# A change to a kernel

A Trainium2 kernel in raw Bass. Each change is traced through the code before it is run; then its result is given, and at the end why.

## The kernel

This version passes the check below. Parts that the changes do not touch are left out, as marked.

~~~python
from contextlib import ExitStack
import numpy as np
import concourse.bass as bass
from concourse import mybir
F32 = mybir.dt.float32
F32R = mybir.dt.float32r
I32 = mybir.dt.int32
U32 = mybir.dt.uint32
ALU = mybir.AluOpType
ACT = mybir.ActivationFunctionType
AXX = mybir.AxisListType.X
B, S, D = 16, 256, 512
# ... lines 13 to 16 left out
NH = 16
# ... lines 18 to 24 left out
        self.sem, self.by, self.n, self.at, self.dry, self.end = sem, by, 0, {}, True, 0
# ... lines 26 to 53 left out
    def wait_ge(self, sem, value):
        if value > self.got.get(id(sem), 0):
            self.eng.wait_ge(sem, value)
            self.got[id(sem)] = value
# ... lines 58 to 63 left out
def front_memory(nc, ctx, m):
# ... lines 65 to 91 left out
    m.xt = c("xt", [128, 4, 512])
    m.cr = c("cr", [128, 2, 512])
    m.ct = c("ct", [128, 3, 4, 128])
# ... lines 95 to 165 left out
def attention_memory(nc, ctx, m):
# ... lines 167 to 182 left out
    m.xt = t("xt", [128, 2, 512])
    m.cT = t("cT", [128, 4, 256])
# ... lines 185 to 199 left out
    m.xo = t("xo", [128, 2, 512])
# ... lines 201 to 205 left out
    m.mah = t("mah", [128, NH, 128], F32R)
    m.mal = t("mal", [128, NH, 128], F32R)
    m.mb = t("mb", [128, NH, 128], F32R)
# ... lines 209 to 211 left out
    m.voh = t("voh", [128, NH, 512], F32R)
    m.vol = t("vol", [128, NH, 512], F32R)
# ... lines 214 to 240 left out
    m.ring = (m.xo[:, :, :].rearrange("p a b -> p (a b)"), m.fac[:, :], *early)
# ... lines 242 to 276 left out
        G, k = divmod(n, NB)
# ... lines 278 to 303 left out
def sync_front(sp, w, K):
    d, m, PE, AC, VE, GP, Q = K.d, K.c, K.PE, K.AC, K.VE, K.GP, K.Q
    left = list(range(0, TILES * 512, 512))
    xsz = d["xs"].rearrange("(p r) l -> p (r l)", p=128)
    def load(h):
        s = h % 2
        w.wait_ge(*Q[f"o{h % 4}"]["out", h - 4])
        w.wait_ge(*AC["xb", h - 4])
        sp.dma_start(m.xt[:, h % 4, :], d["x"][:, 8 * h:8 * h + 8, :]).then_inc(*Q[f"x{h % 4}"]("x", h))
        w.wait_ge(*VE["sx", h - 2])
        sp.dma_start(m.cr[:, s, :], d["ctx"][:, 8 * h:8 * h + 8, :]).then_inc(*Q[f"r{s}"]("cr", h))
        w.wait_ge(*VE["z", 8 * (h - 3) + 7])
        w.wait_ge(*GP["kv", 8 * (h - 3) + 7])
        sp.dma_start(m.ct[:, h % 3, :, :], d["ctxh"][h]).then_inc(*Q[f"c{h % 3}"]("ct", h))
        w.wait_ge(*PE["y", 8 * (h - 3) + 7])
        sp.dma_start(m.t[:, h % 3, :], d["kt"][h]).then_inc(*Q[f"t{h % 3}"]("t", h))
# ... lines 320 to 324 left out
    def store_x1(h):
        w.wait_ge(*VE["out2", h])
        sp.dma_start(d["x1"][:, 8 * h:8 * h + 8, :], m.xt[:, h % 4, :]).then_inc(*Q[f"o{h % 4}"]("out", h))
# ... lines 328 to 342 left out
    def fill(what):
        n = FILLS.index(what)
        s = n % RING
        if n >= RING:
            was = FILLS[n - RING]
            if was[0] in ("turn", "both", "tok"):
                w.wait_ge(*PE["tx", was])
# ... lines 350 to 358 left out
    def load_x1(i):
        w.wait_ge(*Q[f"o{i % 4}"]["out", i])
        w.wait_ge(*Q[f"a{i % 2}"]["xa", i - 2])
        sp.dma_start(m.xr[:, i % 2, :], d["x1"][:, 8 * i:8 * i + 8, :]).then_inc(*Q[f"q{i % 2}"]("xr", i))
    load(0)
    sp.dma_start(m.skip[:, :], d["skipt"]).then_inc(*Q["sk"]("skip"))
    load(1)
    for n, (to, of) in enumerate(((m.gw[:, :, :], "gw"), (m.b1s[:, :], "sb1"), (m.rb, "rb1"), (m.ob[:, :, :], "f0b2"))):
        sp.dma_start(to, d[of]).then_inc(*Q["cc"]("c", n))
    for h in range(NHC):
        for u in range(2):
            for lb in range(4):
                if u == 0 and lb == 2 and h + 2 < NHC:
                    load(h + 2)
# ... lines 373 to 388 left out
        G, k = divmod(n, NB)
# ... lines 390 to 408 left out
    def load_tile(j):
        w.wait_ge(*VE["xt", j - 4])
        for i in range(4):
            to, of = m.xg[32 * i:32 * i + 32, j % 4, :], xsv[j][:, 128 * i:128 * i + 128]
            sp.dma_start(to.rearrange("t (c f) -> t c f", c=4), of.rearrange("(c t) f -> t c f", c=4)).then_inc(*Q[f"l{j % 4}"]("l", j, i))
# ... lines 414 to 416 left out
    w.wait_ge(*PE["tx", ("tok", 0)])
# ... lines 418 to 425 left out
def tensor_front(pe, w, K):
    m, PE, AC, VE, GP, Q = K.c, K.PE, K.AC, K.VE, K.GP, K.Q
# ... lines 428 to 484 left out
    def turn_shared(i):
# ... lines 486 to 491 left out
        t.then_inc(*PE("tx", what))
# ... lines 493 to 568 left out
    def by_token():
# ... lines 570 to 575 left out
        t.then_inc(*PE("tx", what))
    for n in range(STEPS + 2):
        G, k = divmod(n, NB)
# ... lines 579 to 647 left out
def scalar_front(ac, w, K):
    m, PE, AC, VE, GP, Q = K.c, K.PE, K.AC, K.VE, K.GP, K.Q
# ... lines 650 to 656 left out
    def mean(h):
# ... lines 658 to 663 left out
        ac.activation(m.xn[:, s, :], m.xt[:, h % 4, :], ACT.Copy, scale=-1.0 / D, accum_out=m.ag[:, s, 0:1]).then_inc(*AC("mean", h))
    def spread(h):
        s = h % 2
        w.wait_ge(*AC["mean", h])
        ac.activation(m.xn[:, s, :], m.xt[:, h % 4, :], ACT.Square, bias=m.ag[:, s, 0:1], accum_out=m.ag[:, s, 1:2]).then_inc(*AC("ba", h))
# ... lines 669 to 674 left out
    def mean_rows(i):
# ... lines 676 to 680 left out
        ac.activation(m.xb[:, s, :], m.xt[:, i % 4, :], ACT.Copy, scale=-1.0 / D, accum_out=m.ag0[:, s, 0:1]).then_inc(*AC("mean0", i))
    def spread_rows(i):
        s = i % 2
        w.wait_ge(*AC["mean0", i])
        ac.activation(m.xb[:, s, :], m.xt[:, i % 4, :], ACT.Square, bias=m.ag0[:, s, 0:1], accum_out=m.ag0[:, s, 1:2]).then_inc(*AC("ba0", i))
# ... lines 686 to 691 left out
    def norm(h):
# ... lines 693 to 696 left out
        ac.activation(m.xn[:, s, :], m.xt[:, h % 4, :], ACT.Identity, scale=m.rs[:, s, :], bias=m.nm[:, s, :]).then_inc(*AC("xn", h))
# ... lines 698 to 724 left out
    def norm_rows(i):
# ... lines 726 to 729 left out
        ac.activation(m.xb[:, s, :], m.xt[:, i % 4, :], ACT.Identity, scale=m.rs0[:, s, :], bias=m.nm0[:, s, :]).then_inc(*AC("xb", i))
# ... lines 731 to 734 left out
    def shared_rows(i):
        G, t = i // 2, i % 2
        w.wait_ge(*PE["tx", row(i)])
# ... lines 738 to 795 left out
    def expert_hi(j):
# ... lines 797 to 806 left out
        to, c = (m.w1, j) if j < 16 else (m.w2, j - 16)
        copy(to[0][:, 512 * c:512 * c + 512], m.stg[:, i % 2, :]).then_inc(*AC("wh", i))
    for n in range(STEPS + 2):
        G, k = divmod(n, NB)
# ... lines 811 to 835 left out
    def tile_rows(j):
        w.wait_ge(*VE["xt", j])
# ... lines 838 to 871 left out
def vector_front(ve, w, K):
    m, PE, AC, VE, GP, Q = K.c, K.PE, K.AC, K.VE, K.GP, K.Q
    idx, gat = K.idx, K.gat
    B8 = [128, 8, 8]
    def stats(h):
# ... lines 877 to 879 left out
        ve.bn_stats(m.st[:, s, :], m.xt[:, h % 4, :]).then_inc(*VE("bs", h))
# ... lines 881 to 908 left out
    def gather_i(h, u, lb, between):
# ... lines 910 to 912 left out
        ic = m.ct[:, h % 3, lb, 64 * u:64 * u + 64].rearrange("p (b i) -> p b i", i=8).unsqueeze(2).to_broadcast([128, 8, 8, 8])
# ... lines 914 to 923 left out
    def finish(h):
        w.wait_ge(*PE["pr", h])
        w.wait_ge(*GP["sk", h])
        ve.tensor_tensor(m.xt[:, h % 4, :], m.sk[:, h % 2, :], m.PR[:, :], ALU.add).then_inc(*VE("out2", h))
    def stats_rows(i):
# ... lines 929 to 931 left out
        ve.bn_stats(m.st0[:, s, :], m.xt[:, i % 4, :]).then_inc(*VE("bs0", i))
# ... lines 933 to 943 left out
        L, X, I = m.lg[:, s, t, :], m.mx[:, s, t, :], m.ix[:, s, t, :]
# ... lines 945 to 951 left out
        X, I, S_ = m.mx[:, s, :, :], m.ix[:, s, :, :], m.sm[:, s, :, :]
# ... lines 953 to 973 left out
        G, t = i // 2, i % 2
# ... lines 975 to 1017 left out
    def add_rows(i):
        x = m.xr[:, i % 2, :]
        w.wait_ge(*(PE["o2", 2 * i + 1] if i % 2 else PE["o", i]))
        w.wait_ge(*Q[f"q{i % 2}"]["xr", i])
        ve.tensor_tensor(x, x, m.Y[2 * (i // 2 % 2) + i % 2][:, :], ALU.add).then_inc(*VE("add", i))
# ... lines 1023 to 1060 left out
    def by_token():
        v = m.PV[:, 0:128].rearrange("p (a q i) -> p a q i", a=2, q=2)
        w.wait_ge(*PE["tx", ("tok", 0)])
        ve.tensor_copy(idx.rearrange("p i q -> p q i"), v[:, 0, :, :]).then_inc(*VE("itok"))
        ve.tensor_copy(gat.rearrange("p i q -> p q i"), v[:, 1, :, :]).then_inc(*VE("gtok"))
    def expert_lo(j):
        i = j + 8
        to, c = (m.w1, j) if j < 16 else (m.w2, j - 16)
        w.wait_ge(*AC["wh", i])
        ve.tensor_tensor(to[1][:, 512 * c:512 * c + 512], m.stg[:, i % 2, :], f32(to[0][:, 512 * c:512 * c + 512]), ALU.subtract).then_inc(*VE("wl", i))
    for n in range(STEPS + 2):
        G, k = divmod(n, NB)
        if n >= 2 and (n - 2) % NB == NB - 1:
            add_rows(2 * ((n - 2) // NB))
            add_rows(2 * ((n - 2) // NB) + 1)
# ... lines 1076 to 1101 left out
    def tile_turn(j):
# ... lines 1103 to 1105 left out
        ve.transpose(m.xq2[:, j % 2, :, :].rearrange("p k (c t) -> p c k t", c=4),
                     m.xg[:, j % 4, :].rearrange("p (c k f) -> p c k f", c=4, k=4)).then_inc(*VE("xt", j))
# ... lines 1108 to 1132 left out
def gpsimd_front(gp, w, K):
    d, m, PE, AC, VE, GP, Q = K.d, K.c, K.PE, K.AC, K.VE, K.GP, K.Q
# ... lines 1135 to 1147 left out
    def residual(h):
        s = h % 2
        w.wait_ge(*VE["sx", h])
        w.wait_ge(*Q[f"x{h % 4}"]["x", h])
        gp.tensor_tensor(m.sk[:, s, :], m.sk[:, s, :], m.xt[:, h % 4, :], ALU.add).then_inc(*GP("sk", h))
    def product(h, u, mb):
# ... lines 1154 to 1156 left out
        ic = m.ct[:, h % 3, mb, 64 * u:64 * u + 64].rearrange("p (b j) -> p b j", j=8).unsqueeze(3).to_broadcast([128, 8, 8, 8])
        o = m.kf[:, u, mb, :].rearrange("p (b j i) -> p b j i", i=8, j=8)
        w.wait_ge(*AC["vt", h])
        w.wait_ge(*Q[f"c{h % 3}"]["ct", h])
# ... lines 1161 to 1177 left out
    gp.affine_select(out=ident, in_=ident, compare_op=ALU.not_equal, fill=1.0, base=0, pattern=[[-1, 128]], channel_multiplier=1).then_inc(*GP("ident"))
# ... lines 1179 to 1182 left out
    gp.affine_select(out=v3, in_=v3, compare_op=ALU.is_ge, fill=0.0, base=0, pattern=[[-8, 16], [0, 8]], channel_multiplier=1).then_inc(*GP("ob1"))
    w.wait_ge(*GP["ob1"])
    gp.affine_select(out=v3, in_=v3, compare_op=ALU.is_ge, fill=0.0, base=7, pattern=[[8, 16], [0, 8]], channel_multiplier=-1).then_inc(*GP("ones"))
# ... lines 1186 to 1188 left out
    gp.affine_select(out=m.trif, in_=m.onef, compare_op=ALU.is_gt, fill=0.0, base=0, pattern=[[1, 128]], channel_multiplier=-1).then_inc(*GP("trif"))
    gp.iota(m.iota, pattern=[[1, 8]], base=0, channel_multiplier=0, allow_small_or_imprecise_dtypes=True).then_inc(*GP("iota"))
    gp.iota(m.pidx, pattern=[[0, 1]], base=0, channel_multiplier=1, allow_small_or_imprecise_dtypes=True).then_inc(*GP("pidx"))
    gp.iota(m.step, pattern=[[128, TILES]], base=0, channel_multiplier=0, allow_small_or_imprecise_dtypes=True).then_inc(*GP("step"))
# ... lines 1193 to 1199 left out
    for h in range(NHC):
        more = h < LAST
        for u in range(2):
            for lb in range(4):
# ... lines 1204 to 1217 left out
                if u == 1 and lb == 2 and h == 0:
                    residual(0)
                if u == 1 and lb == 2 and more:
                    residual(h + 1)
# ... lines 1222 to 1231 left out
    def store_rows(i):
        w.wait_ge(*VE["add", i])
        gp.dma_start(d["xa"][:, 8 * i:8 * i + 8, :], m.xr[:, i % 2, :]).then_inc(*Q[f"a{i % 2}"]("xa", i))
    for n in range(STEPS + 2):
        G, k = divmod(n, NB)
# ... lines 1237 to 1245 left out
    def tile_bias(j):
        w.wait_ge(*VE["xt", j])
# ... lines 1248 to 1251 left out
        gp.indirect_dma_start(out=m.yt[:, j % 8, :], out_offset=None, in_=d["eb"],
                              in_offset=bass.IndirectOffsetOnAxis(ap=m.en[:, j:j + 1], axis=0)).then_inc(*Q[f"v{j % 8}"]("yb", j))
# ... lines 1254 to 1259 left out
TOTAL = B * NH
# ... lines 1261 to 1265 left out
def rows_whole(m):
    return m.xo[:, :, :].rearrange("p a (k c) -> p (a k) c", c=256)
def misc_order():
# ... lines 1269 to 1279 left out
    for N in range(TOTAL):
        b, h = divmod(N, NH)
        Q, r = divmod(N, 4)
# ... lines 1283 to 1290 left out
        if N + EARLY < NH:
# ... lines 1292 to 1306 left out
    return h % 5 if h < EARLY else h % 2
def ring_prior(h):
    prior = [x for x in range(h) if ring_place(x) == ring_place(h)]
    return prior[-1] if prior else None
def gather_rows(m, b, t):
    flat = m.xT[:, :, :].rearrange("p a b -> p (a b)")
    if b == 0 and t == 1:
        return m.r1[:, 0:2, :].rearrange("p a b -> p (a b)"), m.r2[:, :, :].rearrange("p a b -> p (a b)"), 2
    return flat[:, 0:512], flat[:, 512:1024], 0
def normed(m, b, t):
    return m.xt[:, t, :] if b else (m.r1, m.r2)[t][:, 0:2, :].rearrange("p a b -> p (a b)")
def every_other_head(qr, q4, z, half):
    return qr[half, q4 % 2, :, :].rearrange("p (i z) c -> p z i c", z=2)[:, z, :, :]
def turned_rows_of(ap, c):
    return ap.rearrange("(t u c) l -> u c t l", t=2, c=4)[:, c, :, :]
def kept(b):
    return "tx2" if b < 2 else "tx3"
def halves_of(ap):
    return ap.rearrange("(t p) l -> p t l", t=2)
def sync_attention(sp, w, K):
    d, m, P, A, V, G, Q = K.d, K.t, K.P, K.A, K.V, K.G, K.Q
    def factors(h):
        prior = ring_prior(h)
        if prior is not None:
            w.wait_ge(*P["f", prior])
        sp.dma_start(m.ring[ring_place(h)], d["fac"][h]).then_inc(*Q[f"tm{ring_place(h)}"]("fl", h))
    def keep(b):
# ... lines 1334 to 1352 stand in the diff
            w.wait_ge(*P["f", NH - 2])
            w.wait_ge(*A["wdqh"])
# ... lines 1355 to 1362 stand in the diff
            sp.dma_start(turned_rows_of(d["x3"][b], c), m.xo[32 * c:32 * c + 32, :, :]).then_inc(*Q["to"]("out", b, c))
    def probabilities(N):
        w.wait_ge(*A["nm", 2 * N + 1])
        w.wait_ge(*V["pt", N - 4])
        sp.dma_start(d["fp"][N % 4].rearrange("(i p f) -> p i f", i=4, f=128),
                     m.pr[:, N % 2, :, :, :, :].rearrange("p i k t f -> p i (k t f)")).then_inc(*Q[f"ps{N % 2}"]("ps", N))
        w.wait_ge(*Q[f"ps{N % 2}"]["ps", N])
        w.wait_ge(*V["pt", N - 2])
        sp.dma_start(m.pq[:, N % 2, :], d["fp"][N % 4].rearrange("(p l) -> p l", p=128)).then_inc(*Q[f"pl{N % 2}"]("pl", N))
    w.wait_ge(*K.PE["o2", STEPS - 1])
    w.wait_ge(*K.AC["hf", STEPS - 1])
# ... lines 1374 to 1385 stand in the diff
    w.wait_ge(*K.PE["m1", TILES - 1])
    for h in range(2, 4):
        factors(h)
    sp.dma_start(m.wqr[:, 0, :], d["wqra"]).then_inc(*Q["tw0"]("ra"))
    factors(4)
    w.wait_ge(*K.VE["y2", TILES - 1])
# ... lines 1392 to 1414 stand in the diff
            factors(N + EARLY + 2)
        if N == 3:
            keep(1)
        if N < TOTAL:
            probabilities(N)
        if N == TOTAL - 8:
            sync_dense_begin(sp, w, K)
        if N == TOTAL - 6:
            w.wait_ge(*G["rsum", TOTAL // 2 - 1])
            dense_fetch(sp, w, K, 0)
        if N in (TOTAL - 3, TOTAL - 1):
            dense_fetch(sp, w, K, (N - TOTAL + 5) // 2)
def tensor_attention(pe, w, K):
    m, P, A, V, G, Q = K.t, K.P, K.A, K.V, K.G, K.Q
    ident = K.ident
    def take(*user):
        n = MISC_AT[user]
        if n == 0:
            w.wait_ge(*K.VE["gtok"])
        elif n == 1:
            w.wait_ge(*K.VE["xl1", NT - 1])
        elif n == 2:
            w.wait_ge(*K.AC["hc", TILES - 1])
        else:
            w.wait_ge(*emptied(K, MISC[n - 3]))
        return m.MISC[n % 3]
    def turn(b, t):
        w.wait_ge(*V["xn", b, t])
        M = take("turn", b, t)
        x = normed(m, b, t)
        for k in range(4):
# ... lines 1446 to 1452 stand in the diff
            i = pe.matmul(M[:, 0:256], m.wkc[:, k, :], m.cT[:, k, :], start=k == 0, stop=k == 3)
        i.then_inc(*P("keys", b))
    def values(b):
        w.wait_ge(*A["kc", b])
        M = take("values", b)
        for kb in range(2):
            i = pe.transpose(M[:, 128 * kb:128 * kb + 128], m.kc[:, 128 * kb:128 * kb + 128], ident)
        i.then_inc(*P("kvp", b))
    def krope(b):
        s = b % 2
        w.wait_ge(*A["wkh"])
        w.wait_ge(*V["wkl"])
        w.wait_ge(*A["kh", b])
        w.wait_ge(*V["kl", b])
        M = take("krope", b)
        for z in range(2):
            o = M[:, 256 * z:256 * z + 256]
            pe.matmul(o, m.wkh[:, z, :], m.kch[:, s, :], start=True, stop=False)
            pe.matmul(o, m.wkl[:, z, :], m.kch[:, s, :], start=False, stop=False)
            i = pe.matmul(o, m.wkh[:, z, :], m.kcl[:, s, :], start=False, stop=True)
        i.then_inc(*P("krp", b))
    def qcomp(b):
        w.wait_ge(*A["xT", b, 1])
        w.wait_ge(*Q["tc2"]["cw", 2])
        if b >= PARTS:
            w.wait_ge(*A["wdqh"])
# ... lines 1479 to 1527 left out
    def scores(N):
        b, h = divmod(N, NH)
# ... lines 1530 to 1543 left out
    def av(N):
        s = N // NH % 2
        o = m.PO[N % 2][:, 0:256]
        w.wait_ge(*G["ptl", N])
        w.wait_ge(*V["vl", N // NH])
        w.wait_ge(*V["vw", 4])
        w.wait_ge(*V["otl", N - 2])
        for kb in range(2):
            pe.matmul(o, m.kvh[:, s, kb, :], m.pth[:, N % 2, kb, :], start=kb == 0, stop=False)
            pe.matmul(o, m.kvl[:, s, kb, :], m.pth[:, N % 2, kb, :], start=False, stop=False)
            i = pe.matmul(o, m.kvh[:, s, kb, :], m.ptl[:, N % 2, kb, :], start=False, stop=kb == 1)
        i.then_inc(*P("av", N))
    def vo(N):
        b, h = divmod(N, NH)
        w.wait_ge(*V["otl", N])
        w.wait_ge(*V["vw", h])
        for t in range(2):
            tt = slice(128 * t, 128 * t + 128)
            o = m.PU[t][:, :]
            if h == 0:
                w.wait_ge(*V["add", 2 * (b - 1) + t])
            pe.matmul(o, m.oth[:, N % 2, tt], m.voh[:, h, :], start=h == 0, stop=False)
            pe.matmul(o, m.otl[:, N % 2, tt], m.voh[:, h, :], start=False, stop=False)
            i = pe.matmul(o, m.oth[:, N % 2, tt], m.vol[:, h, :], start=False, stop=h == NH - 1)
            i.then_inc(*P("vo", N, t))
    def weights(h):
        F = m.ring[ring_place(h)]
        w.wait_ge(*Q[f"tm{ring_place(h)}"]["fl", h])
        M = m.T if h == 4 else take("wa", h)
        pe.matmul(M[:, 0:128], F[:, 0:128], F[:, 256:384], start=True, stop=True)
        pe.matmul(M[:, 128:256], F[:, 128:256], F[:, 256:384], start=True, stop=True).then_inc(*P("wa", h))
        M = m.PU[1] if h == 4 else take("wv", h)
        pe.matmul(M[:, :], F[:, 384:512], F[:, 512:1024], start=True, stop=True).then_inc(*P("f", h))
    keys(0)
    values(0)
    for h in range(4):
        weights(h)
    krope(0)
    w.wait_ge(*K.VE["y2", TILES - 1])
    weights(4)
    keep_busy(pe, m.PU[0], ident, 20)
    turn(0, 0)
    keep_busy(pe, m.PU[0], ident, 5)
    turn(0, 1)
    weights(5)
    qcomp(0)
    keys(1)
    qrot(0, 0)
    qrot(0, 1)
    qabs(0)
    weights(6)
# ... lines 1595 to 1601 stand in the diff
            scores(N)
            if r == 3 and 4 * (q4 + 2) < TOTAL:
# ... lines 1604 to 1611 stand in the diff
            if h == (3 if b else 2):
                values(b + 1)
            if h == (7 if b else 3):
                krope(b + 1)
            if h in ((6, 7) if b else (5, 6)):
                turn(b + 1, h - (6 if b else 5))
            if h == 9:
# ... lines 1619 to 1629 stand in the diff
        if N == TOTAL - 1:
            dense_turn(pe, w, K, 0)
            dense_turn(pe, w, K, 1)
        if N == TOTAL:
            dense_turn(pe, w, K, 2)
            dense_turn(pe, w, K, 3)
def scalar_attention(ac, w, K):
    m, P, A, V, G, Q = K.t, K.P, K.A, K.V, K.G, K.Q
    def copy(out, in_):
        return ac.activation(out, in_, ACT.Copy)
    def psum(*user):
        return m.MISC[MISC_AT[user] % 3]
    def turned(b, t):
        w.wait_ge(*P["pmx", 2 * b + t])
        w.wait_ge(*P["qcp", b - 1])
        copy((m.xT if b < PARTS else m.xTh)[:, :, 128 * t:128 * t + 128], psum("turn", b, t)[:, :].rearrange("p (k c) -> p k c", k=4)).then_inc(*A("xT", b, t))
        if b >= PARTS:
            w.wait_ge(*Q["to"]["out", b - 2, 3])
            w.wait_ge(*V["wdql"])
            w.wait_ge(*A["wdqh"])
            copy(rows_whole(m)[:, :, 128 * t:128 * t + 128], psum("turn", b, t)[:, :].rearrange("p (k c) -> p k c", k=4)).then_inc(*A("xf", b, t))
    def keys(b):
        M = psum("keys", b)[:, 0:256]
        w.wait_ge(*P["keys", b])
        w.wait_ge(*P["krp", b - 1])
        w.wait_ge(*P["kvp", b - 1])
        w.wait_ge(*V["krl", b - 1])
        copy(m.kc[:, :].rearrange("p (k i f) -> p i k f", k=2, i=4), M.rearrange("p (i k f) -> p i k f", i=4, k=2)).then_inc(*A("kc", b))
        w.wait_ge(*P["sp", NH * (b - 1) - 1])
        copy(m.kch[:, b % 2, :], M).then_inc(*A("kh", b))
    def values(b):
        w.wait_ge(*P["kvp", b])
        w.wait_ge(*P["av", NH * (b - 1) - 1])
# ... lines 1663 to 1691 left out
    def pturn(N):
        w.wait_ge(*V["pt", N])
        copy(m.pth[:, N % 2, :, :], m.ptq[:, N % 2, :, :]).then_inc(*A("pth", N))
    def av(N):
        w.wait_ge(*P["av", N])
        w.wait_ge(*P["vo", N - 2, 1])
        copy(m.oth[:, N % 2, :], m.PO[N % 2][:, 0:256]).then_inc(*A("oth", N))
    def rope_weights_a():
        w.wait_ge(*Q["tw0"]["ra"])
        copy(m.wra[:, :], m.wqr[:, 0, :]).then_inc(*A("wrah"))
    def rope_weights_b():
        w.wait_ge(*Q["tw1"]["rb"])
        copy(m.wrb[:, :], m.wqr[:, 1, :]).then_inc(*A("wrh"))
    def weights(h):
        M = m.T if h == 4 else psum("wa", h)
        w.wait_ge(*P["wa", h])
        copy(m.mah[:, h, :], M[:, 0:128]).then_inc(*A("mah", h))
        copy(m.mb[:, h, :], M[:, 128:256]).then_inc(*A("mwh", h))
        w.wait_ge(*P["f", h])
        copy(m.voh[:, h, :], (m.PU[1] if h == 4 else psum("wv", h))[:, :]).then_inc(*A("voh", h))
    w.wait_ge(*K.PE["m2", TILES - 1])
    w.wait_ge(*Q["tc"]["c", 3])
    copy(m.wkh[:, :, :], m.wkr[:, :, :]).then_inc(*A("wkh"))
    keys(0)
    values(0)
    rope_weights_a()
    for h in range(5):
        weights(h)
    w.wait_ge(*K.VE["y2", TILES - 1])
    for j in range(TILES - 8, TILES):
        w.wait_ge(*Q[f"y{j % 8}"]["ys", j])
    turned(0, 0)
    turned(0, 1)
    weights(5)
    rope_weights_b()
    qcomp(0)
    keys(1)
    qabs(0)
    weights(6)
    qturn(0)
    weights(7)
# ... lines 1733 to 1746 stand in the diff
            if h == (3 if b else 2):
                values(b + 1)
            if h in ((6, 7) if b else (5, 6)):
                turned(b + 1, h - (6 if b else 5))
            if b == 0 and h == 10:
                w.wait_ge(*P["f", NH - 1])
                w.wait_ge(*P["qcp", 1])
                copy(m.xTl[:, :, :], m.wdq[:, :, :]).then_inc(*A("wdqt"))
            if b == 0 and h == 12:
                w.wait_ge(*V["wdql"])
                copy(m.wdqh[:, :, :], f32(m.xTl[:, :, :])).then_inc(*A("wdqh"))
            if h == 9:
                qcomp(b + 1)
        if N < TOTAL and r == 2 and 4 * (q4 + 1) < TOTAL:
            qturn(q4 + 1)
        if N + EARLY < NH:
# ... lines 1763 to 1770 stand in the diff
            dense_first_hi(ac, w, K, 0)
            dense_first_hi(ac, w, K, 1)
        if N == TOTAL:
            dense_first_hi(ac, w, K, 2)
            dense_first_hi(ac, w, K, 3)
def vector_attention(ve, w, K):
    m, P, A, V, G, Q = K.t, K.P, K.A, K.V, K.G, K.Q
    gat = K.gat
    def psum(*user):
        return m.MISC[MISC_AT[user] % 3]
# ... lines 1781 to 1787 stand in the diff
            ve.scalar_tensor_tensor(out=x, in0=y[k], scalar=gat[:, 2 * b + t, k:k + 1], in1=x,
                                    op0=ALU.mult, op1=ALU.add).then_inc(*V("mix" if k else "mix0", b, t))
    def stats(b, t):
        w.wait_ge(*(G if b else V)["mix", b, t])
        w.wait_ge(*V["xn", b - 1, t])
        ve.bn_stats(m.st[:, t, :], m.xt[:, t, :]).then_inc(*V("bs", b, t))
        w.wait_ge(*V["bs", b, t])
        ve.bn_aggr(m.ag[:, t, :], m.st[:, t, :]).then_inc(*V("ba", b, t))
        w.wait_ge(*V["ba", b, t])
        ve.tensor_scalar(m.rs[:, t, :], m.ag[:, t, 1:2], EPS, None, ALU.add).then_inc(*V("var", b, t))
    def norm(b, t):
        w.wait_ge(*G["rs", b, t])
        if b:
            w.wait_ge(*Q[kept(b)]["x2", b])
        else:
            w.wait_ge(*V["mix", 0, 1])
        ve.tensor_scalar(normed(m, b, t), m.xt[:, t, :], m.ag[:, t, 0:1], m.rs[:, t, :], ALU.subtract, ALU.mult).then_inc(*V("xn", b, t))
    def mask(b):
        w.wait_ge(*Q["tsg"]["sg", b])
        if b > 1:
            w.wait_ge(*V["mk", b - 1, 1])
        else:
            w.wait_ge(*G["mk", 0, 1])
        w.wait_ge(*V["kr3", b])
        ve.tensor_copy(m.sgf[:, 0:2], m.sgi[:, :]).then_inc(*V("sgf", b))
        w.wait_ge(*V["sgf", b])
        ve.tensor_scalar(m.sgf[:, 2:4], m.sgf[:, 0:2], 8.0, None, ALU.subtract).then_inc(*V("sgl", b))
        w.wait_ge(*V["sgl", b])
        w.wait_ge(*G["iota"])
        w.wait_ge(*V["am", (b - 1) * NH - 1, 1])
# ... lines 1818 to 1832 left out
    def krope(b):
# ... lines 1834 to 1848 left out
        w.wait_ge(*P["sp", NH * (b - 1) - 1])
# ... lines 1850 to 1857 left out
    def qrot(q4, t):
# ... lines 1859 to 1865 left out
        w.wait_ge(*Q["tc2"]["cw", 2])
# ... lines 1867 to 1882 left out
    def maxima(N):
        b = N // NH
# ... lines 1885 to 1896 left out
    def pturn(N):
        w.wait_ge(*Q[f"pl{N % 2}"]["pl", N])
        w.wait_ge(*P["av", N - 2])
        ve.transpose(m.ptq[:, N % 2, :, :].rearrange("p k q -> p (k q)").rearrange("p (k c t) -> p c k t", k=4, c=4),
                     m.pq[:, N % 2, :].rearrange("p (c k f) -> p c k f", c=4, k=4)).then_inc(*V("pt", N))
    def av(N):
        w.wait_ge(*A["oth", N])
        ve.tensor_tensor(m.otl[:, N % 2, :], m.PO[N % 2][:, 0:256], f32(m.oth[:, N % 2, :]), ALU.subtract).then_inc(*V("otl", N))
    def add_rows(b):
        w.wait_ge(*Q["txo"]["xo", b, 3])
        for t in range(2):
            w.wait_ge(*P["vo", NH * b + NH - 1, t])
            ve.tensor_tensor(m.xo[:, t, :], m.xo[:, t, :], m.PU[t][:, :], ALU.add).then_inc(*V("add", 2 * b + t))
# ... lines 1910 to 1924 left out
    for h in range(4):
        weights(h)
    w.wait_ge(*K.AC["h2", TILES - 1])
    for j in range(TILES - 8, TILES):
        w.wait_ge(*Q[f"y{j % 8}"]["ys", j])
    mix(0, 0)
    stats(0, 0)
    mix(0, 1)
    norm(0, 0)
    stats(0, 1)
    norm(0, 1)
    krope(0)
    weights(4)
    weights(5)
    rope_weights()
    qcomp(0)
    keys(1)
    qrot(0, 0)
    qrot(0, 1)
    qabs(0)
    weights(6)
    qturn(0)
    qrot(1, 0)
    weights(7)
    for N in range(TOTAL + 6):
        b, h = divmod(N, NH)
# ... lines 1951 to 1970 stand in the diff
                stats(b + 1, 0)
            if h == late + 1:
                norm(b + 1, 0)
                stats(b + 1, 1)
            if h == late + 2:
                norm(b + 1, 1)
            if h == (9 if b else 7):
                mask(b + 1)
            if b and h == 2:
                keys(b + 1)
            if h == (3 if b else 2):
                values(b + 1)
            if h == (7 if b else 3):
                krope(b + 1)
            if b == 0 and h == 11:
                w.wait_ge(*A["wdqt"])
                ve.tensor_tensor(m.wdql[:, :, :], m.wdq[:, :, :], f32(m.xTl[:, :, :]), ALU.subtract).then_inc(*V("wdql"))
            if h == 9:
                qcomp(b + 1)
        if N < TOTAL:
            if r == 2 and 4 * (q4 + 1) < TOTAL:
                qturn(q4 + 1)
        if N + EARLY < NH:
            weights(N + EARLY)
        if N == TOTAL - 7:
            dense_stats(ve, w, K, 0)
# ... lines 1997 to 2009 left out
            dense_first_lo(ve, w, K, 0)
            dense_first_lo(ve, w, K, 1)
        if N == TOTAL:
            dense_first_lo(ve, w, K, 2)
            dense_first_lo(ve, w, K, 3)
def rope_weights_lo(gp, w, K):
    m = K.t
    w.wait_ge(*K.A["wrah"])
    gp.tensor_tensor(m.wrl[:, :], m.wqr[:, 0, :], f32(m.wra[:, :]), ALU.subtract).then_inc(*K.G("wra"))
def gpsimd_attention(gp, w, K):
    d, m, P, A, V, G, Q = K.d, K.t, K.P, K.A, K.V, K.G, K.Q
    idx, gat = K.idx, K.gat
    def gather(b, t):
        y = gather_rows(m, b, t)
        w.wait_ge(*P["qcp", b - 1])
        if b == 1 and t == 0:
            w.wait_ge(*V["mix", 0, 0])
            w.wait_ge(*A["xT", 0, 1])
        if b and t:
            w.wait_ge(*G["mix", b, 0])
        for k in range(2):
            gp.indirect_dma_start(out=y[k], out_offset=None, in_=d["ys"],
                                  in_offset=bass.IndirectOffsetOnAxis(ap=idx[:, 2 * b + t, k:k + 1], axis=0)).then_inc(*Q[f"tyg{y[2] + k}"]("yg", 2 * b + t, k))
    def mix(b, t, ks=(0, 1)):
        y = gather_rows(m, b, t)
        x = m.xt[:, t, :]
# ... lines 2036 to 2042 stand in the diff
        w.wait_ge(*V["var", b, t])
        gp.tensor_tensor(m.rs[:, t, :], m.rs[:, t, :], K.mhalf, ALU.pow).then_inc(*G("rs", b, t))
    def mask():
        w.wait_ge(*Q["tsg"]["sg", 0])
        w.wait_ge(*V["xn", 0, 1])
        gp.tensor_copy(m.sgf[:, 0:2], m.sgi[:, :]).then_inc(*G("sgf", 0))
        w.wait_ge(*G["sgf", 0])
        gp.tensor_scalar(m.sgf[:, 2:4], m.sgf[:, 0:2], 8.0, None, ALU.subtract).then_inc(*G("sgl", 0))
        w.wait_ge(*V["kr3", 0])
        w.wait_ge(*G["sgl", 0])
        w.wait_ge(*G["iota"])
        for t in range(2):
            M = m.mk[:, 0, t, :]
            if t:
                w.wait_ge(*G["mk", 0, 0])
            gp.tensor_scalar(m.mt[:, :], m.iota, m.sgf[:, t:t + 1], NEG, ALU.is_gt, ALU.mult).then_inc(*G("mka", 0, t))
            gp.tensor_scalar(M, m.iota, m.sgf[:, 2 + t:3 + t], NEG, ALU.is_lt, ALU.mult).then_inc(*G("mkb", 0, t))
            w.wait_ge(*G["mkb", 0, t])
            gp.tensor_tensor(M, M, m.mt[:, :], ALU.add).then_inc(*G("mk", 0, t))
    def rotate(n):
        u = n % 2
        w.wait_ge(*V["r2", n])
        gp.tensor_tensor(m.r1[:, n % 4, :], m.r1[:, n % 4, :], m.r2[:, u, :], ALU.add).then_inc(*G("rsum", n))
    def turned(b, t):
        c = slice(128 * t, 128 * t + 128)
        w.wait_ge(*A["xf", b, t])
        gp.tensor_tensor(m.xTl[:, :, c], rows_whole(m)[:, :, c], f32(m.xTh[:, :, c]), ALU.subtract).then_inc(*G("xl", b, t))
    def keep(b):
        w.wait_ge(*G["mix", b, 0])
        w.wait_ge(*G["mix", b, 1])
        gp.dma_start(halves_of(d["x2"][b]), m.xt[:, :, :]).then_inc(*Q["tx3"]("x2", b))
    def pturn(N):
        w.wait_ge(*A["pth", N])
        gp.tensor_tensor(m.ptl[:, N % 2, :, :], m.ptq[:, N % 2, :, :], f32(m.pth[:, N % 2, :, :]), ALU.subtract).then_inc(*G("ptl", N))
    w.wait_ge(*K.PE["m2", TILES - 1])
    w.wait_ge(*K.AC["h2", TILES - 1])
    w.wait_ge(*K.VE["y2", TILES - 1])
    w.wait_ge(*K.VE["gtok"])
    for j in range(TILES - 8, TILES):
        w.wait_ge(*Q[f"y{j % 8}"]["ys", j])
    gather(0, 0)
    gather(0, 1)
    gp.iota(m.iota, pattern=[[1, 256]], base=0, channel_multiplier=0, allow_small_or_imprecise_dtypes=True).then_inc(*G("iota"))
    power(0, 0)
    power(0, 1)
    mask()
    rotate(0)
    rotate(1)
    gather(1, 0)
    rotate(2)
    mix(1, 0)
    rotate(3)
    gather(1, 1)
    mix(1, 1)
# ... lines 2097 to 2104 stand in the diff
            if h == 11:
                mix(b + 2, 0, (0,))
            if h == 12:
                mix(b + 2, 0, (1,))
                gather(b + 2, 1)
            if h == 13:
                mix(b + 2, 1, (0,))
            if h == 14:
                mix(b + 2, 1, (1,))
                keep(b + 2)
        if b + 1 < B:
            if h == (0 if b else 3):
# ... lines 2117 to 2127 stand in the diff
            dense_power(gp, w, K, 0)
        if N == TOTAL - 5:
            dense_power(gp, w, K, 1)
        if N == TOTAL - 3:
# ... lines 2132 to 2139 stand in the diff
    return K.G if k < 3 else K.V
def dense_fetch(sp, w, K, k):
    m, A, Q = K.g, K.A, K.Q
    for j, src in enumerate((K.d["f1w1"][k], K.d["f1w2"][k])):
        i = 2 * k + j
        w.wait_ge(*A["dwh", i - 2])
        w.wait_ge(*low_parts(K, k - 1)["dwl", i - 2])
        sp.dma_start(m.stg[:, j, :], src).then_inc(*Q[f"gw{j}"]("dw", i))
def dense_weights_hi(ac, w, K, k):
    m = K.g
    for j in range(2):
        i = 2 * k + j
        w.wait_ge(*K.Q[f"gw{j}"]["dw", i])
        ac.activation(m.W[:, k, 2 * j, :], m.stg[:, j, :], ACT.Copy).then_inc(*K.A("dwh", i))
def dense_weights_lo(e, w, K, k, done):
    m = K.g
    for j in range(2):
        i = 2 * k + j
        w.wait_ge(*K.A["dwh", i])
        e.tensor_tensor(m.W[:, k, 2 * j + 1, :], m.stg[:, j, :], f32(m.W[:, k, 2 * j, :]), ALU.subtract).then_inc(*done("dwl", i))
def dense_stats(ve, w, K, i):
    m, V, Q = K.g, K.V, K.Q
    G, t, s = i // 4, i % 4, i % 2
    if G:
        w.wait_ge(*Q[f"gx{G % 2}"]["dx", G])
    else:
        w.wait_ge(*Q[f"gs{i}"]["dx0", i])
# ... lines 2167 to 2178 left out
    G, t, s = i // 4, i % 4, i % 2
# ... lines 2180 to 2229 left out
def sync_dense_begin(sp, w, K):
    m, P, V, Q = K.g, K.P, K.V, K.Q
    w.wait_ge(*Q["to"]["out", 1, 3])
# ... lines 2233 to 2238 left out
def sync_dense(sp, w, K):
    m, P, A, V, G, Q = K.g, K.P, K.A, K.V, K.G, K.Q
    def load(g):
        for i in range(4 * (g - 2), 4 * (g - 2) + 4):
            w.wait_ge(*Q[f"go{i % 8}"]["dout", i])
        sp.dma_start(m.xts[g % 2][:, :, :], K.d["x3g"][g]).then_inc(*Q[f"gx{g % 2}"]("dx", g))
# ... lines 2245 to 2247 left out
    for n in range(DSTEPS + 2):
# ... lines 2249 to 2251 left out
        if n == 0:
            w.wait_ge(*P["vo", TOTAL - 1, 1])
            w.wait_ge(*V["add", 2 * B - 1])
            w.wait_ge(*Q["to"]["out", B - 1, 3])
            sp.dma_start(m.b2s[:, :], K.d["f1b2"]).then_inc(*Q["gb1"]("b2"))
            load(1)
        if n >= 2 and (n - 2) % BLOCKS == BLOCKS - 1 and (n - 2) // BLOCKS + 2 < GROUPS:
            load((n - 2) // BLOCKS + 2)
# ... lines 2260 to 2267 left out
    m, P, A, V, G = K.g, K.P, K.A, K.V, K.G
# ... lines 2269 to 2282 left out
    m, P, A, V, G = K.g, K.P, K.A, K.V, K.G
# ... lines 2284 to 2304 left out
def scalar_dense(ac, w, K):
    m, P, A, V, Q = K.g, K.P, K.A, K.V, K.Q
    w.wait_ge(*P["vo", TOTAL - 1, 1])
# ... lines 2308 to 2317 left out
def vector_dense(ve, w, K):
    m, P, A, V, G = K.g, K.P, K.A, K.V, K.G
    w.wait_ge(*P["vo", TOTAL - 1, 1])
    for n in range(DSTEPS + 2):
        g, k = divmod(n, BLOCKS)
        if n < DSTEPS:
            if g == 0 and k + 3 < BLOCKS:
                dense_weights_lo(ve, w, K, k + 3, V)
# ... lines 2326 to 2347 left out
    m, V, G, Q = K.g, K.V, K.G, K.Q
# ... lines 2349 to 2373 left out
def layouts(inputs):
# ... lines 2375 to 2379 left out
    a["ctxb"] = c(ctx.reshape(16, 256, 4, 128).transpose(0, 3, 2, 1))
# ... lines 2381 to 2384 left out
    a["sw1"] = c(i["L0_ffn_shared_w1"].reshape(4, 128, 4, 128).transpose(2, 1, 0, 3).reshape(4, 128, 512))
    a["sw2"] = c(i["L0_ffn_shared_w2"].reshape(4, 128, 512))
    a["sb1"] = c(i["L0_ffn_shared_b1"].reshape(4, 128).T)
    a["rb1"] = c(i["L0_ffn_b1"])
    a["f0b2"] = c(np.stack([i["L0_ffn_b2"], np.tile(i["L0_ffn_shared_b2"], (8, 1))], 1))
    a["gw"] = c(i["L0_ffn_gate_w"].reshape(4, 128, 8).transpose(1, 0, 2))
    a["f1w1"] = c(by_quarter(i["L1_ffn_proj1"].T).reshape(4, 128, 16, 128).transpose(2, 1, 0, 3).reshape(16, 128, 512))
    a["f1w2"] = c(i["L1_ffn_proj2"].T.reshape(16, 128, 512))
    a["f1b1"] = c(i["L1_ffn_proj1_bias"].reshape(16, 128).T)
    a["f1b2"] = c(np.tile(i["L1_ffn_proj2_bias"], (128, 1)))
    uq, qr, dq, kr = i["L1_xattn_W_uq"], i["L1_xattn_W_qr"], i["L1_xattn_W_dq"], i["L1_xattn_W_kr"]
    uqt = uq.T.reshape(16, 128, 192)
    ukt, uvt = [i["L1_xattn_" + n].T.reshape(16, 128, 128) for n in ("W_uk", "W_uv")]
    a["fac"] = c(np.concatenate([uqt, uqt[:, :, 128:], ukt, uvt, i["L1_xattn_W_o"].reshape(16, 128, 512)], -1))
    a["wqra"] = c(qr[:128])
    a["wqrb"] = c(np.concatenate([qr[128:], qr[128:]]))
    a["wkc"] = c(i["L1_xattn_W_kvc"].reshape(4, 128, 128).transpose(1, 0, 2))
    a["wdq"] = c(np.concatenate([dq, dq[:, 128:]], 1).reshape(4, 128, 256).transpose(1, 0, 2))
    sw = np.concatenate([kr[:, 32:], kr[:, :32]], 1)
    a["wkr"] = c(np.stack([np.concatenate([kr, kr], 1), np.concatenate([sw, sw], 1)], 1))
    inv = np.float32(1.0) / np.float32(10000.0) ** (np.arange(32, dtype=np.float32) / np.float32(32))
    ang = np.arange(256, dtype=np.float32)[:, None] * inv
    co, si = np.cos(ang).astype(np.float32), np.sin(ang).astype(np.float32)
    co, si = np.concatenate([co, co], 1), np.concatenate([-si, si], 1)
    a["ck"], a["sk"] = c(np.tile(co.T, (2, 1))), c(np.tile(si.T, (2, 1)))
    a["cq"], a["sq"] = c(co.reshape(2, 128, 64).transpose(1, 0, 2)), c(si.reshape(2, 128, 64).transpose(1, 0, 2))
    return a
DMA_COUNTS = ("sk", *(f"x{i}" for i in range(4)), *(f"c{i}" for i in range(3)), "r0", "r1", "t0", "t1", "t2", *(f"o{i}" for i in range(4)), "z",
              "cc", "n0", "n1", "w0", "w1", "ti", *(f"g{i}" for i in range(RING)), "q0", "q1", "a0", "a1", *(f"s{i}" for i in range(RING)),
              *(f"l{i}" for i in range(4)), *(f"y{i}" for i in range(8)), *(f"v{i}" for i in range(8)),
              "tx", "tct", "tsg", "to", "txo", *(f"tyg{i}" for i in range(4)), "tx2", "tx3", "tc", "tc2", "tw0", "tw1", *(f"tm{i}" for i in range(5)),
              "gx0", "gx1", *(f"gs{i}" for i in range(4)), "gb0", "gb1", *(f"gu{i}" for i in range(4)), *(f"gv{i}" for i in range(4)), "gw0", "gw1", "ps0", "ps1", "pl0", "pl1", *(f"go{i}" for i in range(8)))
def program(nc, d):
    for n in ("x1", "xa", "x2", "x3"):
        d[n] = nc.dram_tensor(n, (B, S, D), F32, kind="Internal").ap()
    d["eb"] = nc.dram_tensor("eb", (NE, D), F32, kind="Internal").ap()
    d["tok"] = nc.dram_tensor("tok", (B * S, 4), F32, kind="Internal").ap()
    d["xn"] = nc.dram_tensor("xn", (B * S, D), F32, kind="Internal").ap()
    for n in ("xs", "ys"):
        d[n] = nc.dram_tensor(n, (128 * TILES, D), F32, kind="Internal").ap()
    def groups(t):
        v = t.rearrange("b (t p) l -> (b t) p l", p=128).rearrange("(g t) p l -> g p t l", t=4)
        return [v[g] for g in range(8)]
    d["x3g"], d["outg"] = groups(d["x3"]), groups(d["out"])
    d["fx"] = nc.dram_tensor("fx", (4 * GROUPS, 128 * D), F32, kind="Internal").ap()
    d["fp"] = nc.dram_tensor("fp", (4, 128 * 512), F32, kind="Internal").ap()
    K = Space()
    K.d = d
    with ExitStack() as ctx:
        K.idx = sb(nc, ctx, "idx", [128, NT, 2], I32)[:, :, :]
        K.gat = sb(nc, ctx, "gat", [128, NT, 2])[:, :, :]
        K.ident = sb(nc, ctx, "ident", [128, 128])[:, :]
        K.mhalf = sb(nc, ctx, "mhalf", [128, 1])[:, :]
        K.b1s = sb(nc, ctx, "b1g", [128, 16])[:, :]
        K.st = sb(nc, ctx, "stg_", [128, 2, 6])[:, :, :]
        K.ag = sb(nc, ctx, "agg", [128, 2, 2])[:, :, :]
        K.rs = sb(nc, ctx, "rsg", [128, 2, 1])[:, :, :]
        K.c, K.t, K.g = Space(), Space(), Space()
        with ExitStack() as mem:
            front_memory(nc, mem, K.c)
# ... lines 2445 to 2450 left out
        K.PE, K.AC, K.VE, K.GP = (count(f"front_{n}_done", 1) for n in ("tensor", "scalar", "vector", "gpsimd"))
        K.P, K.A, K.V, K.G = (count(f"late_{n}_done", 1) for n in ("tensor", "scalar", "vector", "gpsimd"))
        K.Q = {n: count(f"dma_{n}_landed", 16) for n in DMA_COUNTS}
# ... lines 2454 to 2499 left out
~~~

## The check

Each version is built for the chip and then run in the instruction-level simulator with its race detector on. The run must end, and the outputs must be finite and agree with the reference within bounds. A version can fail by a data race, a semaphore race, a deadlock, NaN or inf, wrong values, a read of memory that it has not written, or a refusal by the build. The simulator fills memory that was never written with NaN and refuses most reads of bytes that still belong to an earlier tile.

## Change 1, to the kernel above

~~~diff
--- before.py
+++ after.py
@@ -1334,19 +1334,17 @@
         w.wait_ge(*(G if b else V)["mix", b, 0])
         w.wait_ge(*(G if b else V)["mix", b, 1])
         sp.dma_start(halves_of(d["x2"][b]), m.xt[:, :, :]).then_inc(*Q["tx2"]("x2", b))
-    def context(b):
+    def context(b, k):
         w.wait_ge(*P["keys", b - 1])
-        sp.dma_start(m.cT[:, :, :], d["ctxb"][b]).then_inc(*Q["tct"]("ct", b))
-    def load(b):
+        sp.dma_start(m.cT[:, k, :], d["ctxb"][b][:, k, :]).then_inc(*Q["tct"]("ct", b, k))
+    def load(b, t):
         w.wait_ge(*P["pmx", 2 * b - 1])
         w.wait_ge(*Q[kept(b - 1)]["x2", b - 1])
-        sp.dma_start(m.xt[:, :, :], halves_of(d["xa"][b])).then_inc(*Q["tx"]("xa", b))
-        if b > 1:
-            context(b)
+        sp.dma_start(m.xt[:, t, :], halves_of(d["xa"][b])[:, t, :]).then_inc(*Q["tx"]("xa", b, t))
     def segment(b):
         w.wait_ge(*(V if b > 1 else G)["sgf", b - 1])
         sp.dma_start(m.sgi[:, :], d["seg"][b]).then_inc(*Q["tsg"]("sg", b))
-    def residual(b):
+    def residual(b, c):
         if b:
             w.wait_ge(*Q["to"]["out", b - 1, 3])
         else:
@@ -1355,8 +1353,7 @@
         if 0 < b < B - 1:
             w.wait_ge(*P["qcp", b + 1])
         w.wait_ge(*Q[kept(b)]["x2", b])
-        for c in range(4):
-            sp.dma_start(m.xo[32 * c:32 * c + 32, :, :], turned_rows_of(d["x2"][b], c)).then_inc(*Q["txo"]("xo", b, c))
+        sp.dma_start(m.xo[32 * c:32 * c + 32, :, :], turned_rows_of(d["x2"][b], c)).then_inc(*Q["txo"]("xo", b, c))
     def store(b):
         w.wait_ge(*V["add", 2 * b + 1])
         for c in range(4):
@@ -1374,12 +1371,14 @@
     w.wait_ge(*K.VE["add", NT - 1])
     w.wait_ge(*Q["a0"]["xa", NT - 2])
     w.wait_ge(*Q["a1"]["xa", NT - 1])
-    sp.dma_start(m.cT[:, :, :], d["ctxb"][0]).then_inc(*Q["tct"]("ct", 0))
+    for k in range(4):
+        sp.dma_start(m.cT[:, k, :], d["ctxb"][0][:, k, :]).then_inc(*Q["tct"]("ct", 0, k))
     for n, (to, of) in enumerate(((m.wkc[:, :, :], "wkc"), (m.wkr[:, :, :], "wkr"), (m.ck[:, :], "ck"), (m.sk[:, :], "sk"))):
         sp.dma_start(to, d[of]).then_inc(*Q["tc"]("c", n))
     for h in range(2):
         factors(h)
-    sp.dma_start(m.xt[:, :, :], halves_of(d["xa"][0])).then_inc(*Q["tx"]("xa", 0))
+    for t in range(2):
+        sp.dma_start(m.xt[:, t, :], halves_of(d["xa"][0])[:, t, :]).then_inc(*Q["tx"]("xa", 0, t))
     for n, (to, of) in enumerate(((m.wdq[:, :, :], "wdq"), (m.cq[:, :, :], "cq"), (m.sq[:, :, :], "sq"))):
         sp.dma_start(to, d[of]).then_inc(*Q["tc2"]("cw", n))
     sp.dma_start(m.sgi[:, :], d["seg"][0]).then_inc(*Q["tsg"]("sg", 0))
@@ -1392,23 +1391,29 @@
     w.wait_ge(*V["mix", 0, 0])
     factors(5)
     sp.dma_start(m.wqr[:, 1, :], d["wqrb"]).then_inc(*Q["tw1"]("rb"))
-    context(1)
+    for k in range(4):
+        context(1, k)
     factors(6)
     factors(7)
     keep(0)
     factors(8)
     factors(9)
-    load(1)
+    load(1, 0)
+    load(1, 1)
     segment(1)
-    for N in range(TOTAL + 7):
+    for N in range(TOTAL + 8):
         b, h = divmod(N, NH)
-        if N >= 6 and (N - 6) % NH == NH - 1:
-            store((N - 6) // NH)
-        if 5 <= N < TOTAL and (N - 5) % NH == (12 if N - 5 < NH else 8):
-            residual((N - 5) // NH)
+        if N >= 7 and (N - 7) % NH == NH - 1:
+            store((N - 7) // NH)
+        if 6 <= N < TOTAL + 2:
+            for c in range(4):
+                if (N - 6) % NH == (11 if N - 6 < NH else 8) + c:
+                    residual((N - 6) // NH, c)
         if N < TOTAL and b + 2 < B:
-            if h == 10:
-                load(b + 2)
+            if h in (9, 11):
+                load(b + 2, h // 11)
+            if 3 <= h < 7:
+                context(b + 2, h - 3)
             if h == 14:
                 segment(b + 2)
         if N + EARLY + 2 < NH:
@@ -1446,7 +1451,7 @@
             i = pe.transpose(M[:, 128 * k:128 * k + 128], x[:, 128 * k:128 * k + 128], ident)
         i.then_inc(*P("pmx", 2 * b + t))
     def keys(b):
-        w.wait_ge(*Q["tct"]["ct", b])
+        w.wait_ge(*Q["tct"]["ct", b, 3])
         w.wait_ge(*Q["tc"]["c", 3])
         M = take("keys", b)
         for k in range(4):
@@ -1595,7 +1600,7 @@
     qturn(0)
     qrot(1, 0)
     weights(7)
-    for N in range(TOTAL + 5):
+    for N in range(TOTAL + 6):
         b, h = divmod(N, NH)
         q4, r = divmod(N, 4)
         if N < TOTAL:
@@ -1604,8 +1609,8 @@
                 qrot(q4 + 2, 0)
             if r == 0 and 4 * (q4 + 1) < TOTAL:
                 qrot(q4 + 1, 1)
-        if N >= 5:
-            vo(N - 5)
+        if N >= 6:
+            vo(N - 6)
         if b + 1 < B:
             if b and h == 2:
                 keys(b + 1)
@@ -1619,11 +1624,11 @@
                 qcomp(b + 1)
         if N < TOTAL and r == 2 and 4 * (q4 + 1) < TOTAL:
             qturn(q4 + 1)
-        if 3 <= N <= TOTAL + 2:
-            av(N - 3)
+        if 4 <= N <= TOTAL + 3:
+            av(N - 4)
         if N + EARLY < NH:
             weights(N + EARLY)
-        if N == TOTAL + 2:
+        if N == TOTAL + 3:
             dense_first(pe, w, K, 0, 0)
         if N < TOTAL and N % 2 == 0 and N // 2 + 1 < TOTAL // 2:
             qabs(N // 2 + 1)
@@ -1733,14 +1738,14 @@
     for N in range(TOTAL + 5):
         b, h = divmod(N, NH)
         q4, r = divmod(N, 4)
-        if 4 <= N <= TOTAL + 3:
-            av(N - 4)
+        if 5 <= N <= TOTAL + 4:
+            av(N - 5)
         if 1 <= N <= TOTAL:
             normalise(N - 1)
         if N < TOTAL:
             exps(N)
-        if 2 <= N <= TOTAL + 1:
-            pturn(N - 2)
+        if 3 <= N <= TOTAL + 2:
+            pturn(N - 3)
         if b + 1 < B:
             if b and h == 2:
                 keys(b + 1)
@@ -1763,8 +1768,8 @@
             weights(N + EARLY)
         if N < TOTAL and N % 2 == 0 and N // 2 + 1 < TOTAL // 2:
             qabs(N // 2 + 1)
-        if N in (TOTAL - 4, TOTAL - 2, TOTAL):
-            k = (N - TOTAL + 4) // 2
+        if N in (TOTAL - 3, TOTAL - 1, TOTAL + 1):
+            k = (N - TOTAL + 3) // 2
             w.wait_ge(*P["vo", TOTAL - NH + 4 * k + 3, 1])
             dense_weights_hi(ac, w, K, k)
         if N == TOTAL - 1:
@@ -1781,7 +1786,7 @@
     def mix(b, t):
         y = gather_rows(m, b, t)
         x = m.xt[:, t, :]
-        w.wait_ge(*Q["tx"]["xa", b])
+        w.wait_ge(*Q["tx"]["xa", b, t])
         for k in range(2):
             w.wait_ge(*Q[f"tyg{y[2] + k}"]["yg", 2 * b + t, k])
             w.wait_ge(*V["mix0", b, t if k else -1])
@@ -1951,20 +1956,20 @@
         q4, r = divmod(N, 4)
         if N < TOTAL:
             maxima(N)
-        if 2 <= N <= TOTAL + 1:
-            pturn(N - 2)
+        if 3 <= N <= TOTAL + 2:
+            pturn(N - 3)
         if N < TOTAL and N % 2 and (N + 1) // 2 < TOTAL // 2:
             qabs((N + 1) // 2)
-        if 4 <= N <= TOTAL + 3:
-            av(N - 4)
+        if 5 <= N <= TOTAL + 4:
+            av(N - 5)
         if N < TOTAL:
             if r == 3 and 4 * (q4 + 2) < TOTAL:
                 qrot(q4 + 2, 0)
             if r == 0 and 4 * (q4 + 1) < TOTAL:
                 qrot(q4 + 1, 1)
             inverses(N)
-        if N >= 5 and (N - 5) % NH == NH - 1:
-            add_rows((N - 5) // NH)
+        if N >= 6 and (N - 6) % NH == NH - 1:
+            add_rows((N - 6) // NH)
         if b + 1 < B:
             late = 0 if b else 3
             if h == late:
@@ -2036,7 +2041,7 @@
         for k in ks:
             w.wait_ge(*Q[f"tyg{y[2] + k}"]["yg", 2 * b + t, k])
             gp.tensor_scalar(y[k], y[k], gat[:, 2 * b + t, k:k + 1], None, ALU.mult).then_inc(*G("gated", b, t, k))
-            w.wait_ge(*Q["tx"]["xa", b])
+            w.wait_ge(*Q["tx"]["xa", b, t])
             w.wait_ge(*G["gated", b, t, k])
             gp.tensor_tensor(x, x, y[k], ALU.add).then_inc(*G("mix" if k else "mix0", b, t))
     def power(b, t):
@@ -2097,8 +2102,13 @@
     for N in range(TOTAL + 4):
         b, h = divmod(N, NH)
         q4, r = divmod(N, 4)
-        if 2 <= N <= TOTAL + 1:
-            pturn(N - 2)
+        if 3 <= N <= TOTAL + 2:
+            pturn(N - 3)
+        if N < TOTAL:
+            if r == 3 and 4 * (q4 + 2) < TOTAL:
+                rotate(2 * (q4 + 2))
+            if r == 0 and 0 < N < TOTAL - 4:
+                rotate(2 * (q4 + 1) + 1)
         if b + 2 < B:
             if h == 10:
                 gather(b + 2, 0)
@@ -2117,11 +2127,6 @@
                 power(b + 1, 0)
             if h == (1 if b else 4):
                 power(b + 1, 1)
-        if N < TOTAL:
-            if r == 3 and 4 * (q4 + 2) < TOTAL:
-                rotate(2 * (q4 + 2))
-            if r == 0 and 0 < N < TOTAL - 4:
-                rotate(2 * (q4 + 1) + 1)
         if b + 1 < B and b and h in (7, 8):
             turned(b + 1, h - 7)
         if N == TOTAL - 7:
@@ -2132,8 +2137,8 @@
             dense_power(gp, w, K, 2)
         if N == TOTAL - 2:
             dense_power(gp, w, K, 3)
-        if N in (TOTAL - 4, TOTAL - 2, TOTAL):
-            dense_weights_lo(gp, w, K, (N - TOTAL + 4) // 2, G)
+        if N in (TOTAL - 3, TOTAL - 1, TOTAL + 1):
+            dense_weights_lo(gp, w, K, (N - TOTAL + 3) // 2, G)
 GROUPS, BLOCKS = 8, 16
 DSTEPS = GROUPS * BLOCKS
 def low_parts(K, k):
~~~

### Trace

1. The diff, hunk by hunk.
 - Sync helpers: `context(b, k)` moves one quarter of `m.cT`, and `load(b, t)` moves one half of `m.xt`. Each increments the old single semaphore, `tct` or `tx`. `residual(b, c)` moves one 32-partition part of `m.xo` on `txo`.
 - Sync prologue: four `ct` DMAs for b=0, two `xa` DMAs for b=0, four for `context(1, k)`, then `load(1, 0)` and `load(1, 1)`.
 - Sync loop: now TOTAL+8 trips, with store at N-7, residual parts at N-6, load at h 9 and 11, and context at h 3..6.
 - Tensor: `keys` waits for `ct, b, 3`, vo lags by 6, av by 4, the loop is TOTAL+6, and `dense_first` is at TOTAL+3.
 - Scalar: av lags by 5, pturn by 3, and the dense weights shift by one.
 - Vector: `mix` waits for `xa, b, t`, pturn lags by 3, av by 5, add_rows by 6.
 - Gpsimd: `mix` waits for `xa, b, t`, pturn lags by 3, rotate moves ahead of the gathers, and the dense low parts shift by one.

2. Later `vo` and `av`: do the last trips exist? TOTAL is 256. Tensor runs N to 261: `vo(N - 6)` reaches 255, and av(255) is at 259, inside `4 <= N <= TOTAL + 3`. Scalar and vector av(255) is at 260; scalar's range(261) contains it. Gpsimd runs to 259: pturn(255) is at 258 and its dense part at 257. The vector loop goes to 261, so add_rows(15) at N=261 runs. Sync store(15) is at 262, within 264 trips. All present.

3. Slots of the lagged chain. `pt` N waits for `P["av", N - 2]`, and that av waited for `ptl` N-2 and so for `pth` N-2, so `ptq` and `pth` at N%2 are free. `oth` N waits for `vo` N-2, placed at tensor trip N+4 against scalar trip N+5. `PO[N % 2]` waits for `otl` N-2: tensor trip N+4, vector trip N+3. `pq` N%2 waits for `pt` N-2, a vector trip N+1 item, which needs the `pl` load of sync trip N-2. The waits travel with the helpers, and no cycle shows.

4. Could store and `turned` block each other? Scalar `turned(b+1, 0)` at h=6 waits for `out, b-1, 3`. store(b-1) is now at sync trip 16b+6, at its top. Before it, sync trip 16b+5 needs `nm` of head 16b+5, which by its place belongs to scalar's normalise at trip 16b+6, ahead of `turned` (body left out). It also needs `pt` 16b+3, on vector trip 16b+6, whose av 16b+1 is on tensor trip 16b+5. add_rows(b-1) is at vector trip 16b+5 and needs the residual part 3 of sync trip 16b+1. The order holds.

5. Residual parts. For b=0, N-6 = 11..14 gives trips 17..20, with add_rows(0) at 21. For b=15, N-6 = 248..251 gives N = 254..257, under 258. Each part repeats the waits for `out, b-1, 3`, `qcp` and `x2`. add_rows waits only for `xo, b, 3`, the last count on `txo`. Its value 64(b+1) needs all four DMAs in full, and no later one is issued before add_rows has finished, because the next residual waits for `out, b, 3`. Closed.

6. Context quarters: `keys(b)` waits for `ct, b, 3`, value 64(b+1). The next quarters wait for `P["keys", b - 1]`, so only these four can be in flight and the value is their full total. At h=3, `context(b+2, 0)` waits for keys(b+1), issued at tensor h=2. Closed by the same full-total argument.

7. Load halves. b=0 first:
 `for t in range(2): sp.dma_start(m.xt[:, t, :], ...).then_inc(*Q["tx"]("xa", 0, t))`.
 Nothing stands between the two. Both add 16 to `tx`: by the counting of `count(..., 16)` the first is recorded at 16 and the second at 32. Vector `mix(0, 0)` does `w.wait_ge(*Q["tx"]["xa", 0, 0])`, that is, `tx` >= 16, and then updates `m.xt[:, 0, :]`. Can other increments meet 16? The DMA for t=1 is in flight at the same time and increments the same semaphore. The Trainium skill's DMA page says that a DMA's sixteen increments come from engines that finish independently, that completion is not FIFO per issuing engine, and that two in-flight DMAs sharing one semaphore can let the earlier wait pass early. Eight counts from each half would satisfy the wait with half 0 not landed.

8. Does some other wait in `mix(0, 0)` close it? The printed lines wait for `tyg` of the gather and `V["mix0", ...]`. The gathers are gated by front-end ends, not by `tx`. Neither of these waits is on `tx`.

9. Does it recur? `load(1, 0)` and `load(1, 1)` are issued back to back, and gpsimd `mix(1, 0)` waits for `xa, 1, 0` = 48. Both halves are in flight towards 64. In the loop, `load(b + 2, 0)` is at h=9 and `load(b + 2, 1)` at h=11. The second waits for `pmx` 2b+3 and `x2` b+1, the same conditions as the first. Gpsimd's `mix(b + 2, 0, (0,))` at h=11 waits for 32(b+2)+16. Before the change one DMA carried both halves, so each value on `tx` belonged to one transfer.

10. Is a partial wait on a shared DMA semaphore used elsewhere? In the printed lines `keys` waits for `c, 3` on `tc` even though `wkc` is entry 0, `qcomp` waits for `cw, 2` even though `wdq` is entry 0, and the gathers of (0,0) and (0,1) use separate `tyg` semaphores. Those are full totals or separate counts; `xa, b, 0` is the exception. The counter class body is left out. It could alter the value only by mapping the key to something other than its own count, which nothing printed suggests.

11. Rotate's move on gpsimd: it waits for `V["r2", n]`, and the vector's qrot is placed in the same trip after av(N-5). That needs `oth` from scalar av(N-5), fed by tensor av at trip N-1, whose `ptl` came from an earlier gpsimd trip. No cycle.

12. Ranking: the lags and splits of `xo` and `cT` hold. The `tx` fault exists on every schedule, since both increments are unordered with the wait for the first. It is first met at `mix(0, 0)`. The forecast is that the race detector reports a wait on `tx` that different increments can meet. A data race on `m.xt[:, 0, :]` is the same fault seen from memory and comes second.

Verdict before the run: it fails with a semaphore race (chance of passing: 6 in 100).

### Result

The version failed with a semaphore race.

~~~text
SemaphoreRace: Pool (I-43916) waits for semaphore $166 dma_tx_landed >= 48, which can be met by SP (I-1233) (incremented it to 48) and also by SP (I-1234) (incremented it to 64): on hardware the wait may pass after either.
~~~

## Trying a fix

Steps 7 and 9 found this fault. The message's 48 is `xa, 1, 0`, awaited in Pool's `mix(1, 0)`; I-1233 and I-1234 are `load(1, 0)` and `load(1, 1)`, reaching 48 and 64 unordered. Each half gets its own count, in the prologue and loop too.

~~~diff
--- before.py
+++ after.py
@@ -1341,5 +1341,5 @@
         w.wait_ge(*P["pmx", 2 * b - 1])
         w.wait_ge(*Q[kept(b - 1)]["x2", b - 1])
-        sp.dma_start(m.xt[:, t, :], halves_of(d["xa"][b])[:, t, :]).then_inc(*Q["tx"]("xa", b, t))
+        sp.dma_start(m.xt[:, t, :], halves_of(d["xa"][b])[:, t, :]).then_inc(*Q[f"tx{t}"]("xa", b, t))
     def segment(b):
         w.wait_ge(*(V if b > 1 else G)["sgf", b - 1])
@@ -1379,5 +1379,5 @@
         factors(h)
     for t in range(2):
-        sp.dma_start(m.xt[:, t, :], halves_of(d["xa"][0])[:, t, :]).then_inc(*Q["tx"]("xa", 0, t))
+        sp.dma_start(m.xt[:, t, :], halves_of(d["xa"][0])[:, t, :]).then_inc(*Q[f"tx{t}"]("xa", 0, t))
     for n, (to, of) in enumerate(((m.wdq[:, :, :], "wdq"), (m.cq[:, :, :], "cq"), (m.sq[:, :, :], "sq"))):
         sp.dma_start(to, d[of]).then_inc(*Q["tc2"]("cw", n))
@@ -1787,5 +1787,5 @@
         y = gather_rows(m, b, t)
         x = m.xt[:, t, :]
-        w.wait_ge(*Q["tx"]["xa", b, t])
+        w.wait_ge(*Q[f"tx{t}"]["xa", b, t])
         for k in range(2):
             w.wait_ge(*Q[f"tyg{y[2] + k}"]["yg", 2 * b + t, k])
@@ -2042,5 +2042,5 @@
             w.wait_ge(*Q[f"tyg{y[2] + k}"]["yg", 2 * b + t, k])
             gp.tensor_scalar(y[k], y[k], gat[:, 2 * b + t, k:k + 1], None, ALU.mult).then_inc(*G("gated", b, t, k))
-            w.wait_ge(*Q["tx"]["xa", b, t])
+            w.wait_ge(*Q[f"tx{t}"]["xa", b, t])
             w.wait_ge(*G["gated", b, t, k])
             gp.tensor_tensor(x, x, y[k], ALU.add).then_inc(*G("mix" if k else "mix0", b, t))
@@ -2418,5 +2418,5 @@
               "cc", "n0", "n1", "w0", "w1", "ti", *(f"g{i}" for i in range(RING)), "q0", "q1", "a0", "a1", *(f"s{i}" for i in range(RING)),
               *(f"l{i}" for i in range(4)), *(f"y{i}" for i in range(8)), *(f"v{i}" for i in range(8)),
-              "tx", "tct", "tsg", "to", "txo", *(f"tyg{i}" for i in range(4)), "tx2", "tx3", "tc", "tc2", "tw0", "tw1", *(f"tm{i}" for i in range(5)),
+              "tx0", "tx1", "tct", "tsg", "to", "txo", *(f"tyg{i}" for i in range(4)), "tx2", "tx3", "tc", "tc2", "tw0", "tw1", *(f"tm{i}" for i in range(5)),
               "gx0", "gx1", *(f"gs{i}" for i in range(4)), "gb0", "gb1", *(f"gu{i}" for i in range(4)), *(f"gv{i}" for i in range(4)), "gw0", "gw1", "ps0", "ps1", "pl0", "pl1", *(f"go{i}" for i in range(8)))
 def program(nc, d):
~~~

Each half of batch b now waits for 16(b + 1) on its own semaphore. The next increment of either follows `pmx` 2b+1, which follows both mixes, so it is ordered after the wait. The patch adds one semaphore; $166 plus the 49 names listed after `tx` suggests room below 256. The `tct` and `txo` waits take full totals. A left-out user of `tx`, or a fault in the moved lags that the first report hid, remains the risk. Chance of passing: 82 in 100.

The patched version passed the check.

The pass confirms that a semaphore for each half, `tx0` and `tx1`, removes the reported race in the simulator; the patched version was not run on a chip. It cures the fault: a wait on `tx0` or `tx1` can now be met only by transfers of its own half, of which one is in flight at a time. The split halves, `ct` quarters and `xo` parts stay, at the price of one more semaphore. The vector engine's `mix(0, 0)` hunk was not tested alone. The printed lines show no further place to mend.

## Why change 1 failed

Where the DMAs that it counts can still be in flight, a wait for a count is safe only if each increment it did not count is ordered after the wait, or after the increments that it counted. The race detector's message rests on that rule, and the Trainium skill's DMA page gives the reason: engines finish independently.

A chip could be harmed: Pool could add into `m.xt[:, 0, :]` before the half lands. That page reports stale reads on trn2 from such sharing. In the kernel before the change one DMA per b carried both halves.

The trace in hindsight. The forecast was right. Step 7 decided it, and step 9 reached the reported wait.

Step 12 missed the place that was reported: "It is first met at `mix(0, 0)`". The message names Pool, whose first wait on `tx` is in `mix(1, 0)`. By the printed code the wait for 16 in `mix(0, 0)` comes earlier; why it was not reported first is not shown.

Step 4 is false for b=1: "the residual part 3 of sync trip 16b+1". There residual(0, 3) stands at trip 20, still before 21.

Step 5 is too broad: "Each part repeats the waits for `out, b-1, 3`, `qcp` and `x2`". For b=0 the code waits for `P["f", NH - 2]` and `A["wdqh"]` in place of the first, and `qcp` is waited for only when `0 < b < B - 1`; its conclusion holds.

Step 6 is false for b=0: "issued at tensor h=2". `keys(1)` stands before the loop, so its conclusion holds.

The pass of the patched version settles, for the simulator, the doubts on lags, `xo` parts and `cT` quarters. Step 4 leaned on the left-out `normalise` body, step 10 on the left-out counter class.

To carry over. When one DMA is split into pieces that keep a shared semaphore, check every wait on it: where the pieces can still be in flight at the wait, unless each increment that the wait does not count is ordered after that wait, or after the increments that it counts, each piece needs its own semaphore or the reader must wait for the full total of all that can be in flight.
